# A change to a kernel

A Trainium2 kernel in Tile for eight cores. Each change is traced through the code before it is run; then its result is given, and at the end why.

## The inputs

From the reference program:

~~~python
kernel_name = 'mk_prb_d1_jaxref_r8_5b882e'
~~~

The reference program's inputs, by name, type and shape, before any split over the cores:

~~~text
L0_attn_x: bfloat16 [16, 256, 128]
L0_attn_Wq: bfloat16 [128, 128]
L0_attn_bq: bfloat16 [128]
L0_attn_Wk: bfloat16 [128, 128]
L0_attn_bk: bfloat16 [128]
L0_attn_Wv: bfloat16 [128, 128]
L0_attn_bv: bfloat16 [128]
L0_attn_Wo: bfloat16 [128, 128]
L0_attn_bo: bfloat16 [128]
L0_attn_phase_modulators: bfloat16 [16, 16]
L0_attn_interference_weights: bfloat16 [16]
L0_ffn_gate_w: bfloat16 [8, 128]
L0_ffn_w1: bfloat16 [8, 128, 512]
L0_ffn_b1: bfloat16 [8, 512]
L0_ffn_w2: bfloat16 [8, 512, 128]
L0_ffn_b2: bfloat16 [8, 128]
~~~

## The kernel

This version passes the check below.

~~~python
import numpy as np
import concourse.bass as bass
import concourse.tile as tile
from concourse import mybir
from concourse.masks import make_identity
DT = mybir.dt
ALU = mybir.AluOpType
ACT = mybir.ActivationFunctionType
AX = mybir.AxisListType
BF, F32, I32 = DT.bfloat16, DT.float32, DT.int32
ALL = ("core_a", "core_b", "hbm")
NB, SEQ, EMB = 16, 256, 128
NT = NB * SEQ // 128
WL, HD, HPC = 16, 8, 2
NE, DFF, CAP = 8, 512, 640
NCH = 2
CB = NB // NCH
CT = CB * 2
SCALE = 1.0 / float(np.sqrt(HD))
def input_shard_spec():
    return {
        "L0_attn_Wq": (None, ALL),
        "L0_attn_Wk": (None, ALL),
        "L0_attn_Wv": (None, ALL),
        "L0_attn_bq": (ALL,),
        "L0_attn_bk": (ALL,),
        "L0_attn_phase_modulators": (None, ALL),
    }
def kernel(tc, ins, outs):
    nc = tc.nc
    ins = {k: v[tuple(slice(None) for _ in v.shape)] for k, v in ins.items()}
    V, S, G, PE = nc.vector, nc.scalar, nc.gpsimd, nc.tensor
    x = ins["L0_attn_x"]
    out = outs[0][:, :, :]
    groups = [list(range(8))]
    pid = G.partition_id()
    with (
        tc.sbuf_pool(name="const", bufs=1) as cp,
        tc.sbuf_pool(name="work", bufs=2) as wp,
        tc.sbuf_pool(name="epool", bufs=4) as ep,
        tc.psum_pool(name="ps_s", bufs=3) as ps_s,
        tc.psum_pool(name="ps_pv", bufs=2) as ps_pv,
        tc.psum_pool(name="ps_m", bufs=3) as ps_m,
    ):
        xs = cp.tile([128, NT, EMB], BF, name="xs")
        xv = x.rearrange("b (t p) e -> p (b t) e", p=128)
        for i, (a, b) in enumerate(((0, 4), (4, 10), (10, 16), (16, 24), (24, 32))):
            (nc.sync, nc.scalar)[i % 2].dma_start(out=xs[:, a:b, :], in_=xv[:, a:b, :])
        wqk = cp.tile([128, 128], BF, name="wqk")
        G.memset(wqk[:], 0.0)
        for j, nm in enumerate(("L0_attn_Wq", "L0_attn_Wk")):
            nc.sync.dma_start(
                out=wqk[:, 64 * j : 64 * j + 64].rearrange("p (h c) -> p h c", h=2)[:, :, 0:HD],
                in_=ins[nm].rearrange("e (h d) -> e h d", h=HPC),
            )
        wv = cp.tile([128, HPC * HD], BF, name="wv")
        nc.sync.dma_start(out=wv[:], in_=ins["L0_attn_Wv"][:, :])
        bqk = cp.tile([128, 1], BF, name="bqk")
        G.memset(bqk[:], 0.0)
        for j, nm in enumerate(("L0_attn_bq", "L0_attn_bk")):
            for h in range(HPC):
                nc.sync.dma_start(
                    out=bqk[64 * j + 32 * h : 64 * j + 32 * h + HD, :],
                    in_=ins[nm][h * HD : (h + 1) * HD].unsqueeze(1),
                )
        pm = cp.tile([128, WL, HPC], BF, name="pm")
        nc.scalar.dma_start(out=pm[:], in_=ins["L0_attn_phase_modulators"].unsqueeze(0).broadcast_to([128, WL, HPC]))
        iwb = cp.tile([128, WL], BF, name="iwb")
        nc.scalar.dma_start(out=iwb[:], in_=ins["L0_attn_interference_weights"].unsqueeze(0).broadcast_to([128, WL]))
        xo = cp.tile([128, 4, EMB], BF, name="xo")
        G.dma_start(out=xo[:], in_=x[bass.ds(pid * 2, 2), :, :].rearrange("b (t p) e -> p (b t) e", p=128))
        gw = cp.tile([NE, EMB], BF, name="gw")
        nc.sync.dma_start(out=gw[:], in_=ins["L0_ffn_gate_w"][:, :])
        b1r = cp.tile([32, 128], BF, name="b1r")
        nc.sync.dma_start(out=b1r[:], in_=ins["L0_ffn_b1"].rearrange("e (j f) -> (e j) f", f=128))
        b2r = cp.tile([1, NE, EMB], BF, name="b2r")
        nc.sync.dma_start(out=b2r[:], in_=ins["L0_ffn_b2"].unsqueeze(0))
        bvc = cp.tile([128, 1], BF, name="bvc")
        nc.sync.dma_start(out=bvc[:], in_=ins["L0_attn_bv"].unsqueeze(1))
        bor = cp.tile([1, EMB], BF, name="bor")
        nc.sync.dma_start(out=bor[:], in_=ins["L0_attn_bo"].unsqueeze(0))
        wo = cp.tile([128, EMB], BF, name="wo")
        nc.sync.dma_start(out=wo[:], in_=ins["L0_attn_Wo"][:, :])
        w1s = cp.tile([128, NE, DFF], BF, name="w1s")
        nc.sync.dma_start(out=w1s[:], in_=ins["L0_ffn_w1"].rearrange("e d f -> d e f"))
        w2s = cp.tile([128, NE, 4, EMB], BF, name="w2s")
        for e in range(NE):
            nc.sync.dma_start(out=w2s[:, e], in_=ins["L0_ffn_w2"][e].rearrange("(j p) d -> p j d", p=128))
        ident = cp.tile([128, 128], BF, name="ident")
        make_identity(nc, ident[:])
        identf = cp.tile([128, 128], F32, name="identf")
        make_identity(nc, identf[:])
        ones = cp.tile([128, 128], F32, name="ones")
        G.memset(ones[:], 1.0)
        onesb = cp.tile([128, 128], BF, name="onesb")
        G.memset(onesb[:], 1.0)
        tri = cp.tile([128, 128], BF, name="tri")
        G.memset(tri[:], 1.0)
        G.affine_select(out=tri[:], in_=tri[:], compare_op=ALU.is_ge, fill=0.0, base=0,
                        pattern=[[1, 128]], channel_multiplier=-1)
        lt = cp.tile([128, 8, 8], F32, name="lt")
        G.memset(lt[:], 1.0)
        G.affine_select(out=lt[:], in_=lt[:], compare_op=ALU.is_gt, fill=0.0, base=0,
                        pattern=[[1, 8], [-1, 8]], channel_multiplier=0)
        sel = cp.tile([128, 8], F32, name="sel")
        G.tensor_copy(out=sel[:].unsqueeze(1), in_=lt[:, bass.ds(pid, 1), :])
        epst = cp.tile([128, 1], F32, name="epst")
        G.memset(epst[:], 1e-5)
        ewt = cp.tile([128, NE], F32, name="ewt")
        G.iota(ewt[:], pattern=[[-1, NE]], base=NE, channel_multiplier=0, allow_small_or_imprecise_dtypes=True)
        nf = WL * HPC
        pmf = cp.tile([128, nf], F32, name="pmf")
        V.tensor_copy(out=pmf[:].rearrange("p (h w) -> p w h", h=HPC), in_=pm[:])
        ki = cp.tile([128, nf], I32, name="ki")
        V.tensor_scalar(out=ki[:], in0=pmf[:], scalar1=float(1 / np.pi), scalar2=None, op0=ALU.mult)
        kf = cp.tile([128, nf], F32, name="kf")
        V.tensor_copy(out=kf[:], in_=ki[:])
        PI_HI = 3.140625
        PI_LO = float(np.pi - 3.140625)
        V.scalar_tensor_tensor(out=pmf[:], in0=kf[:], scalar=-PI_HI, in1=pmf[:], op0=ALU.mult, op1=ALU.add)
        V.scalar_tensor_tensor(out=pmf[:], in0=kf[:], scalar=-PI_LO, in1=pmf[:], op0=ALU.mult, op1=ALU.add)
        sn = cp.tile([128, nf], F32, name="sn")
        S.activation(out=sn[:], in_=pmf[:], func=ACT.Sin)
        V.tensor_tensor(out=sn[:], in0=sn[:], in1=sn[:], op=ALU.mult)
        scl = cp.tile([128, nf], F32, name="scl")
        V.tensor_scalar(out=scl[:], in0=sn[:], scalar1=-SCALE, scalar2=SCALE, op0=ALU.mult, op1=ALU.add)
        iw16 = cp.tile([128, WL], F32, name="iw16")
        V.tensor_scalar(out=iw16[:], in0=iwb[:], scalar1=1.0 / WL, scalar2=None, op0=ALU.mult)
        siw = cp.tile([128, 1], F32, name="siw")
        V.tensor_reduce(out=siw[:], in_=iw16[:], axis=AX.X, op=ALU.add)
        def ln_stats(src, n, tag):
            st = wp.tile([128, n, 6], F32, name="st" + tag)
            for t in range(n):
                V.bn_stats(out=st[:, t, :], in_=src[:, t, :])
            sm = wp.tile([128, n], F32, name="sm" + tag)
            V.tensor_tensor(out=sm[:], in0=st[:, :, 1], in1=st[:, :, 4], op=ALU.add)
            df = wp.tile([128, n], F32, name="df" + tag)
            V.tensor_tensor(out=df[:], in0=st[:, :, 1], in1=st[:, :, 4], op=ALU.subtract)
            vs = wp.tile([128, n], F32, name="vs" + tag)
            V.tensor_tensor(out=vs[:], in0=st[:, :, 2], in1=st[:, :, 5], op=ALU.add)
            V.tensor_tensor(out=df[:], in0=df[:], in1=df[:], op=ALU.mult)
            V.scalar_tensor_tensor(out=vs[:], in0=df[:], scalar=32.0, in1=vs[:], op0=ALU.mult, op1=ALU.add)
            lg = wp.tile([128, n], F32, name="lg" + tag)
            S.activation(out=lg[:], in_=vs[:], func=ACT.Ln, scale=1.0 / 128, bias=epst[:])
            rs = wp.tile([128, n], F32, name="rs" + tag)
            S.activation(out=rs[:], in_=lg[:], func=ACT.Exp, scale=-0.5)
            nm = wp.tile([128, n], F32, name="nm" + tag)
            V.scalar_tensor_tensor(out=nm[:], in0=sm[:], scalar=-0.5, in1=rs[:], op0=ALU.mult, op1=ALU.mult)
            return sm, rs, nm
        xnT = cp.tile([128, NT * 128], BF, name="xnT")
        qT = cp.tile([64, NT * 128], BF, name="qT")
        kT = cp.tile([64, NT * 128], BF, name="kT")
        v9 = cp.tile([128, NT, HPC, HD + 1], BF, name="v9")
        G.memset(v9[:], 1.0)
        ssb = [[cp.tile([128, CB, 2, SEQ], F32, name=f"s{h}{c}") for c in range(NCH)] for h in range(HPC)]
        def prologue(t0, t1, first):
            n = t1 - t0
            sm, rs, nm = ln_stats(xs[:, t0:t1, :], n, f"_{n}")
            for g in range(t0, t1, 4):
                xn = wp.tile([128, 4, EMB], BF, name="xn")
                for t in range(4):
                    i = g - t0 + t
                    V.tensor_scalar(out=xn[:, t, :], in0=xs[:, g + t, :], scalar1=rs[:, i : i + 1],
                                    scalar2=nm[:, i : i + 1], op0=ALU.mult, op1=ALU.add)
                pt = ps_m.tile([128, 512], BF, name="mm")
                for t in range(4):
                    PE.transpose(pt[:, 128 * t : 128 * t + 128], xn[:, t, :], ident[:])
                cols = slice(g * 128, g * 128 + 512)
                (S.copy if first else V.tensor_copy)(out=xnT[:, cols], in_=pt[:])
                pq = ps_m.tile([128, 512], F32, name="mm")
                PE.matmul(pq[:], lhsT=wqk[:], rhs=xnT[:, cols], start=True, stop=True)
                V.tensor_scalar(out=qT[:, cols], in0=pq[0:64, :], scalar1=bqk[0:64, :], scalar2=None, op0=ALU.add)
                V.tensor_scalar(out=kT[:, cols], in0=pq[64:128, :], scalar1=bqk[64:128, :], scalar2=None, op0=ALU.add)
                pvv = ps_m.tile([128, 4, HPC, HD], F32, name="mm")
                for t in range(4):
                    PE.matmul(pvv[:, t], lhsT=xnT[:, (g + t) * 128 : (g + t + 1) * 128], rhs=wv[:], start=True, stop=True)
                V.tensor_copy(out=v9[:, g : g + 4, :, 0:HD], in_=pvv[:])
                for b in (g // 2, g // 2 + 1):
                    for h in range(HPC):
                        ps = ps_s.tile([128, 2, SEQ], F32, name="ps")
                        for kt in range(2):
                            PE.matmul(ps[:, kt], lhsT=kT[32 * h : 32 * h + HD, (2 * b + kt) * 128 : (2 * b + kt + 1) * 128],
                                      rhs=qT[32 * h : 32 * h + HD, b * SEQ : (b + 1) * SEQ], start=True, stop=True)
                        V.tensor_copy(out=ssb[h][b // CB][:, b % CB], in_=ps[:])
        base = cp.tile([128, 4, EMB], BF, name="base")
        base_all = cp.tile([128, 8, 4, EMB], BF, name="base_all")
        def moe():
            sm, rs, nm = ln_stats(xo[:], 4, "_o")
            xno = wp.tile([128, 4, EMB], BF, name="xno")
            for t in range(4):
                V.tensor_scalar(out=xno[:, t, :], in0=xo[:, t, :], scalar1=rs[:, t : t + 1],
                                scalar2=nm[:, t : t + 1], op0=ALU.mult, op1=ALU.add)
            yield
            pg = ps_m.tile([128, 512], BF, name="mm")
            PE.transpose(pg[:, 0:NE], gw[:], ident[0:NE, 0:NE])
            PE.transpose(pg[:, 128:160], b1r[:], ident[0:32, 0:32])
            gT = cp.tile([128, NE], BF, name="gT")
            V.tensor_copy(out=gT[:], in_=pg[:, 0:NE])
            b1s = cp.tile([128, 32], F32, name="b1s")
            V.tensor_copy(out=b1s[:], in_=pg[:, 128:160])
            yield
            pt = ps_m.tile([128, 512], BF, name="mm")
            for t in range(4):
                PE.transpose(pt[:, 128 * t : 128 * t + 128], xo[:, t, :], ident[:])
            xoT = cp.tile([128, 512], BF, name="xoT")
            V.tensor_copy(out=xoT[:], in_=pt[:])
            pt2 = ps_m.tile([128, 512], BF, name="mm")
            for t in range(4):
                PE.transpose(pt2[:, 128 * t : 128 * t + 128], xno[:, t, :], ident[:])
            xnoT = cp.tile([128, 512], BF, name="xnoT")
            V.tensor_copy(out=xnoT[:], in_=pt2[:])
            yield
            pl = ps_m.tile([128, 5, NE], F32, name="mm")
            for t in range(4):
                PE.matmul(pl[:, t], lhsT=xoT[:, 128 * t : 128 * t + 128], rhs=gT[:], start=True, stop=True)
            PE.matmul(pl[:, 4], lhsT=onesb[:], rhs=gT[:], start=True, stop=True)
            gs = cp.tile([128, NE], F32, name="gs")
            V.tensor_scalar(out=gs[:], in0=pl[:, 4], scalar1=-0.5, scalar2=None, op0=ALU.mult)
            lgt = cp.tile([128, 4, NE], F32, name="lgt")
            for t in range(4):
                V.scalar_tensor_tensor(out=lgt[:, t], in0=gs[:], scalar=sm[:, t : t + 1], in1=pl[:, t], op0=ALU.mult, op1=ALU.add)
            V.tensor_tensor(out=lgt[:], in0=lgt[:], in1=rs[:].unsqueeze(2).broadcast_to([128, 4, NE]), op=ALU.mult)
            mx = cp.tile([128, 4], F32, name="mx")
            V.tensor_reduce(out=mx[:], in_=lgt[:], axis=AX.X, op=ALU.max)
            mxb = mx[:].unsqueeze(2).broadcast_to([128, 4, NE])
            V.tensor_tensor(out=lgt[:], in0=lgt[:], in1=mxb, op=ALU.subtract)
            yield
            mk = cp.tile([128, 4, NE], F32, name="mk")
            V.scalar_tensor_tensor(out=mk[:], in0=lgt[:], scalar=0.0, in1=ewt[:].unsqueeze(1).broadcast_to([128, 4, NE]),
                                   op0=ALU.is_equal, op1=ALU.mult)
            fm = cp.tile([128, 4], F32, name="fm")
            V.tensor_reduce(out=fm[:], in_=mk[:], axis=AX.X, op=ALU.max)
            mkb = cp.tile([128, 4, NE], BF, name="mkb")
            V.tensor_tensor(out=mkb[:], in0=mk[:], in1=fm[:].unsqueeze(2).broadcast_to([128, 4, NE]), op=ALU.is_equal)
            ex = cp.tile([128, 4, NE], F32, name="ex")
            S.activation(out=ex[:], in_=lgt[:], func=ACT.Exp)
            zz = cp.tile([128, 4], F32, name="zz")
            V.tensor_reduce(out=zz[:], in_=ex[:], axis=AX.X, op=ALU.add)
            pr = cp.tile([128, 4], F32, name="pr")
            V.reciprocal(out=pr[:], in_=zz[:])
            yield
            pc = ps_m.tile([128, 4, NE], F32, name="mm")
            pcs = ps_m.tile([128, NE], F32, name="mm")
            for t in range(4):
                PE.matmul(pcs[:], lhsT=onesb[:], rhs=mkb[:, t], start=(t == 0), stop=(t == 3))
            cnt = cp.tile([128, NE], F32, name="cnt")
            V.tensor_copy(out=cnt[:], in_=pcs[:])
            cnt_all = cp.tile([128, 8, NE], F32, name="cnt_all")
            with tc.collective(replica_groups=groups, shared_outs=[cnt_all[:]], sems=1) as cc:
                inc = cc.remote_dma_broadcast_einops(cnt_all[:], cnt[:], remote_sem=cc.sems[0], repeat="R p f -> S p R f")
                cc.wait_inc(cc.sems[0], inc, acquire=[cnt_all[:]])
            for t in range(4):
                for t2 in range(t + 1):
                    PE.matmul(pc[:, t], lhsT=(tri if t2 == t else onesb)[:], rhs=mkb[:, t2], start=(t2 == 0), stop=(t2 == t))
            rk = cp.tile([128, 4, NE], F32, name="rk")
            V.tensor_copy(out=rk[:], in_=pc[:])
            yield
            off = cp.tile([128, 8, NE], F32, name="off")
            V.tensor_tensor(out=off[:], in0=cnt_all[:], in1=sel[:].unsqueeze(2).broadcast_to([128, 8, NE]), op=ALU.mult)
            offs = cp.tile([128, NE], F32, name="offs")
            V.tensor_reduce(out=offs[:], in_=off[:].rearrange("p r e -> p e r"), axis=AX.X, op=ALU.add)
            V.tensor_tensor(out=rk[:], in0=rk[:], in1=offs[:].unsqueeze(1).broadcast_to([128, 4, NE]), op=ALU.add)
            gate = cp.tile([128, 4, NE], F32, name="gate")
            V.scalar_tensor_tensor(out=gate[:], in0=rk[:], scalar=CAP + 0.5, in1=mkb[:], op0=ALU.is_lt, op1=ALU.mult)
            V.tensor_tensor(out=gate[:], in0=gate[:], in1=pr[:].unsqueeze(2).broadcast_to([128, 4, NE]), op=ALU.mult)
            yield
            bvr = cp.tile([128, 128], BF, name="bvr")
            V.tensor_scalar(out=bvr[:], in0=onesb[:], scalar1=bvc[:], scalar2=None, op0=ALU.mult)
            pb = ps_m.tile([128, 2, EMB], F32, name="mm")
            PE.matmul(pb[:, 0], lhsT=bvr[:], rhs=wo[:], start=True, stop=True)
            PE.matmul(pb[:, 1], lhsT=onesb[0:1, :], rhs=bor[:], start=True, stop=True)
            crow = cp.tile([128, EMB], F32, name="crow")
            V.tensor_scalar(out=crow[:], in0=pb[:, 0], scalar1=siw[:], scalar2=None, op0=ALU.mult)
            V.tensor_tensor(out=crow[:], in0=crow[:], in1=pb[:, 1], op=ALU.add)
            acc = cp.tile([128, 4, EMB], F32, name="macc")
            V.tensor_tensor(out=acc[:], in0=xo[:], in1=crow[:].unsqueeze(1).broadcast_to([128, 4, EMB]), op=ALU.add)
            yield
            for e in range(NE):
                hts = []
                for j in range(4):
                    ph = ps_m.tile([128, 512], F32, name="mm")
                    PE.matmul(ph[:], lhsT=w1s[:, e, 128 * j : 128 * j + 128], rhs=xnoT[:], start=True, stop=True)
                    ht = wp.tile([128, 512], BF, name=f"ht{j}")
                    V.tensor_scalar(out=ht[:], in0=ph[:], scalar1=b1s[:, 4 * e + j : 4 * e + j + 1], scalar2=0.0,
                                    op0=ALU.add, op1=ALU.max)
                    hts.append(ht)
                    if j == 1:
                        yield
                yield
                py = ps_m.tile([128, 4, EMB], F32, name="mm")
                PE.matmul(py[:], lhsT=onesb[0:1, :], rhs=b2r[:, e, :].unsqueeze(1).broadcast_to([1, 4, EMB]), start=True, stop=False)
                for t in range(4):
                    for j in range(4):
                        PE.matmul(py[:, t], lhsT=hts[j][:, 128 * t : 128 * t + 128], rhs=w2s[:, e, j], start=False,
                                  stop=(t == 3 and j == 3))
                for t in range(4):
                    dst = base if e == NE - 1 else acc
                    V.scalar_tensor_tensor(out=dst[:, t], in0=py[:, t], scalar=gate[:, t, e : e + 1], in1=acc[:, t],
                                           op0=ALU.mult, op1=ALU.add)
                yield
            with tc.collective(replica_groups=groups, shared_outs=[base_all[:]], sems=1) as cc:
                inc = cc.remote_dma_broadcast_einops(base_all[:], base[:], remote_sem=cc.sems[0], repeat="R p t f -> S p R t f")
                cc.wait_inc(cc.sems[0], inc, acquire=[base_all[:]])
            yield
        comb = cp.tile([128, NCH, CT, HPC, HD], BF, name="comb")
        combT = cp.tile([16, NT * 128], BF, name="combT")
        combA = cp.tile([128, NT * 128], BF, name="combA")
        mit = moe()
        def pump():
            next(mit, None)
        prologue(0, 4, True)
        prologue(4, CT, False)
        done2 = [CT]
        for c in range(NCH):
            for h in range(HPC):
                acc = wp.tile([128, CT, HD], F32, name="acc")
                for w in range(WL):
                    E = ep.tile([128, CB, 2, SEQ], BF, name="E")
                    sc = scl[:, h * WL + w : h * WL + w + 1]
                    pieces = ((0, 2), (2, CB)) if (c == 0 and h == 0 and w < 2) else ((0, CB),)
                    for a, b in pieces:
                        S.activation(out=E[:, a:b], in_=ssb[h][c][:, a:b], func=ACT.Exp, scale=sc)
                    pv = ps_pv.tile([128, CT, HD + 1], F32, name="pv")
                    for b in range(CB):
                        for qt in range(2):
                            for kt in range(2):
                                PE.matmul(pv[:, 2 * b + qt], lhsT=E[:, b, kt, 128 * qt : 128 * qt + 128],
                                          rhs=v9[:, 2 * (c * CB + b) + kt, h, :], start=(kt == 0), stop=(kt == 1))
                    r = wp.tile([128, CT], F32, name="r")
                    V.reciprocal(out=r[:], in_=pv[:, :, HD])
                    p = acc if w == 0 else wp.tile([128, CT, HD], F32, name="p")
                    V.scalar_tensor_tensor(out=p[:], in0=pv[:, :, 0:HD], scalar=iw16[:, w : w + 1],
                                           in1=r[:].unsqueeze(2).broadcast_to([128, CT, HD]), op0=ALU.mult, op1=ALU.mult)
                    if w == WL - 1:
                        G.tensor_tensor(out=comb[:, c, :, h, :], in0=acc[:], in1=p[:], op=ALU.add)
                    elif w:
                        G.tensor_tensor(out=acc[:], in0=acc[:], in1=p[:], op=ALU.add)
                    if c == 0 and h == 0 and w < 4:
                        prologue(CT + 4 * w, CT + 4 * w + 4, False)
                    else:
                        pump()
            for g in range(0, CT, 4):
                pt = ps_m.tile([16, 512], BF, name="mm")
                for t in range(4):
                    PE.transpose(pt[:, 128 * t : 128 * t + 128], comb[:, c, g + t].rearrange("p h d -> p (h d)"), ident[:])
                V.tensor_copy(out=combT[:, (c * CT + g) * 128 : (c * CT + g + 4) * 128], in_=pt[:])
        for _ in mit:
            pass
        with tc.collective(replica_groups=groups, shared_outs=[combA[:]], sems=1) as cc:
            inc = cc.remote_dma_broadcast_einops(combA[:], combT[:], remote_sem=cc.sems[0], repeat="R p f -> S (R p) f")
            cc.wait_inc(cc.sems[0], inc, acquire=[combA[:]])
        ov = out.rearrange("b (t p) e -> p (b t) e", p=128)
        bav = base_all[:].rearrange("p r t e -> p (r t) e")
        for g in range(0, NT, 4):
            po = ps_m.tile([128, 4, EMB], F32, name="mm")
            for t in range(4):
                PE.matmul(po[:, t], lhsT=combA[:, (g + t) * 128 : (g + t + 1) * 128], rhs=wo[:], start=True, stop=True)
            ot = wp.tile([128, 4, EMB], BF, name="ot")
            V.tensor_tensor(out=ot[:], in0=po[:], in1=bav[:, g : g + 4, :], op=ALU.add)
            (nc.sync, nc.scalar)[(g // 4) % 2].dma_start(out=ov[:, g : g + 4, :], in_=ot[:])
~~~

## The check

Each version is built for the chip and then run in the instruction-level simulator with its race detector on. The run must end, and the outputs must be finite and agree with the reference within bounds. A version can fail by a data race, a semaphore race, a deadlock, NaN or inf, wrong values, a read of memory that it has not written, or a refusal by the build. The simulator fills memory that was never written with NaN and refuses most reads of bytes that still belong to an earlier tile. Tile gives a tile its slot at its first write; tiles of one tag take their slots in the order in which the code first writes them, while other ready work may be reordered; a deadlock over slots is found when the kernel is built.

## Change 1, to the kernel above

~~~diff
--- before.py
+++ after.py
@@ -13,9 +13,10 @@
 NT = NB * SEQ // 128
 WL, HD, HPC = 16, 8, 2
 NE, DFF, CAP = 8, 512, 640
-NCH = 2
-CB = NB // NCH
+CB = 8
 CT = CB * 2
+PIECES = ((0, 0, 2), (0, 2, 8), (1, 0, 8), (0, 8, 16), (1, 8, 14), (1, 14, 16))
+SENDS = {2: (0, 8), 4: (8, 14), 5: (14, 16)}
 SCALE = 1.0 / float(np.sqrt(HD))
 def input_shard_spec():
     return {
@@ -104,8 +105,6 @@
                         pattern=[[1, 8], [-1, 8]], channel_multiplier=0)
         sel = cp.tile([128, 8], F32, name="sel")
         G.tensor_copy(out=sel[:].unsqueeze(1), in_=lt[:, bass.ds(pid, 1), :])
-        epst = cp.tile([128, 1], F32, name="epst")
-        G.memset(epst[:], 1e-5)
         ewt = cp.tile([128, NE], F32, name="ewt")
         G.iota(ewt[:], pattern=[[-1, NE]], base=NE, channel_multiplier=0, allow_small_or_imprecise_dtypes=True)
         nf = WL * HPC
@@ -140,10 +139,18 @@
             V.tensor_tensor(out=vs[:], in0=st[:, :, 2], in1=st[:, :, 5], op=ALU.add)
             V.tensor_tensor(out=df[:], in0=df[:], in1=df[:], op=ALU.mult)
             V.scalar_tensor_tensor(out=vs[:], in0=df[:], scalar=32.0, in1=vs[:], op0=ALU.mult, op1=ALU.add)
-            lg = wp.tile([128, n], F32, name="lg" + tag)
-            S.activation(out=lg[:], in_=vs[:], func=ACT.Ln, scale=1.0 / 128, bias=epst[:])
+            V.tensor_scalar(out=vs[:], in0=vs[:], scalar1=1.0 / 128, scalar2=1e-5, op0=ALU.mult, op1=ALU.add)
+            yi = wp.tile([128, n], I32, name="yi" + tag)
+            V.tensor_scalar(out=yi[:], in0=vs[:].bitcast(I32), scalar1=1, scalar2=None, op0=ALU.arith_shift_right)
+            V.tensor_scalar(out=yi[:], in0=yi[:], scalar1=-1.0, scalar2=float(0x5F3759DF), op0=ALU.mult, op1=ALU.add)
             rs = wp.tile([128, n], F32, name="rs" + tag)
-            S.activation(out=rs[:], in_=lg[:], func=ACT.Exp, scale=-0.5)
+            y = yi[:].bitcast(F32)
+            for it in range(3):
+                t = wp.tile([128, n], F32, name="nt" + tag)
+                V.scalar_tensor_tensor(out=t[:], in0=y, scalar=-0.5, in1=y, op0=ALU.mult, op1=ALU.mult)
+                V.tensor_tensor(out=t[:], in0=t[:], in1=vs[:], op=ALU.mult)
+                V.scalar_tensor_tensor(out=rs[:], in0=t[:], scalar=1.5, in1=y, op0=ALU.add, op1=ALU.mult)
+                y = rs[:]
             nm = wp.tile([128, n], F32, name="nm" + tag)
             V.scalar_tensor_tensor(out=nm[:], in0=sm[:], scalar=-0.5, in1=rs[:], op0=ALU.mult, op1=ALU.mult)
             return sm, rs, nm
@@ -152,7 +159,7 @@
         kT = cp.tile([64, NT * 128], BF, name="kT")
         v9 = cp.tile([128, NT, HPC, HD + 1], BF, name="v9")
         G.memset(v9[:], 1.0)
-        ssb = [[cp.tile([128, CB, 2, SEQ], F32, name=f"s{h}{c}") for c in range(NCH)] for h in range(HPC)]
+        ssb = [cp.tile([128, NB, 2, SEQ], F32, name=f"s{h}") for h in range(HPC)]
         def prologue(t0, t1, first):
             n = t1 - t0
             sm, rs, nm = ln_stats(xs[:, t0:t1, :], n, f"_{n}")
@@ -181,7 +188,7 @@
                         for kt in range(2):
                             PE.matmul(ps[:, kt], lhsT=kT[32 * h : 32 * h + HD, (2 * b + kt) * 128 : (2 * b + kt + 1) * 128],
                                       rhs=qT[32 * h : 32 * h + HD, b * SEQ : (b + 1) * SEQ], start=True, stop=True)
-                        V.tensor_copy(out=ssb[h][b // CB][:, b % CB], in_=ps[:])
+                        V.tensor_copy(out=ssb[h][:, b], in_=ps[:])
         base = cp.tile([128, 4, EMB], BF, name="base")
         base_all = cp.tile([128, 8, 4, EMB], BF, name="base_all")
         def moe():
@@ -302,59 +309,61 @@
                 inc = cc.remote_dma_broadcast_einops(base_all[:], base[:], remote_sem=cc.sems[0], repeat="R p t f -> S p R t f")
                 cc.wait_inc(cc.sems[0], inc, acquire=[base_all[:]])
             yield
-        comb = cp.tile([128, NCH, CT, HPC, HD], BF, name="comb")
-        combT = cp.tile([16, NT * 128], BF, name="combT")
-        combA = cp.tile([128, NT * 128], BF, name="combA")
+        comb = cp.tile([128, NT, HPC, HD], BF, name="comb")
         mit = moe()
-        def pump():
-            next(mit, None)
-        prologue(0, 4, True)
-        prologue(4, CT, False)
-        done2 = [CT]
-        for c in range(NCH):
-            for h in range(HPC):
-                acc = wp.tile([128, CT, HD], F32, name="acc")
-                for w in range(WL):
-                    E = ep.tile([128, CB, 2, SEQ], BF, name="E")
-                    sc = scl[:, h * WL + w : h * WL + w + 1]
-                    pieces = ((0, 2), (2, CB)) if (c == 0 and h == 0 and w < 2) else ((0, CB),)
-                    for a, b in pieces:
-                        S.activation(out=E[:, a:b], in_=ssb[h][c][:, a:b], func=ACT.Exp, scale=sc)
-                    pv = ps_pv.tile([128, CT, HD + 1], F32, name="pv")
-                    for b in range(CB):
-                        for qt in range(2):
-                            for kt in range(2):
-                                PE.matmul(pv[:, 2 * b + qt], lhsT=E[:, b, kt, 128 * qt : 128 * qt + 128],
-                                          rhs=v9[:, 2 * (c * CB + b) + kt, h, :], start=(kt == 0), stop=(kt == 1))
-                    r = wp.tile([128, CT], F32, name="r")
-                    V.reciprocal(out=r[:], in_=pv[:, :, HD])
-                    p = acc if w == 0 else wp.tile([128, CT, HD], F32, name="p")
-                    V.scalar_tensor_tensor(out=p[:], in0=pv[:, :, 0:HD], scalar=iw16[:, w : w + 1],
-                                           in1=r[:].unsqueeze(2).broadcast_to([128, CT, HD]), op0=ALU.mult, op1=ALU.mult)
-                    if w == WL - 1:
-                        G.tensor_tensor(out=comb[:, c, :, h, :], in0=acc[:], in1=p[:], op=ALU.add)
-                    elif w:
-                        G.tensor_tensor(out=acc[:], in0=acc[:], in1=p[:], op=ALU.add)
-                    if c == 0 and h == 0 and w < 4:
-                        prologue(CT + 4 * w, CT + 4 * w + 4, False)
-                    else:
-                        pump()
-            for g in range(0, CT, 4):
-                pt = ps_m.tile([16, 512], BF, name="mm")
-                for t in range(4):
-                    PE.transpose(pt[:, 128 * t : 128 * t + 128], comb[:, c, g + t].rearrange("p h d -> p (h d)"), ident[:])
-                V.tensor_copy(out=combT[:, (c * CT + g) * 128 : (c * CT + g + 4) * 128], in_=pt[:])
-        for _ in mit:
-            pass
-        with tc.collective(replica_groups=groups, shared_outs=[combA[:]], sems=1) as cc:
-            inc = cc.remote_dma_broadcast_einops(combA[:], combT[:], remote_sem=cc.sems[0], repeat="R p f -> S (R p) f")
-            cc.wait_inc(cc.sems[0], inc, acquire=[combA[:]])
         ov = out.rearrange("b (t p) e -> p (b t) e", p=128)
         bav = base_all[:].rearrange("p r t e -> p (r t) e")
-        for g in range(0, NT, 4):
-            po = ps_m.tile([128, 4, EMB], F32, name="mm")
-            for t in range(4):
-                PE.matmul(po[:, t], lhsT=combA[:, (g + t) * 128 : (g + t + 1) * 128], rhs=wo[:], start=True, stop=True)
-            ot = wp.tile([128, 4, EMB], BF, name="ot")
-            V.tensor_tensor(out=ot[:], in0=po[:], in1=bav[:, g : g + 4, :], op=ALU.add)
-            (nc.sync, nc.scalar)[(g // 4) % 2].dma_start(out=ov[:, g : g + 4, :], in_=ot[:])
+        def finish(b0, b1):
+            n = 2 * (b1 - b0)
+            cT = cp.tile([16, n * 128], BF, name=f"cT{b0}")
+            cA = cp.tile([128, n * 128], BF, name=f"cA{b0}")
+            for g in range(0, n, 4):
+                pt = ps_m.tile([16, 512], BF, name="mm")
+                for t in range(4):
+                    PE.transpose(pt[:, 128 * t : 128 * t + 128], comb[:, 2 * b0 + g + t].rearrange("p h d -> p (h d)"), ident[:])
+                V.tensor_copy(out=cT[:, g * 128 : (g + 4) * 128], in_=pt[:])
+            with tc.collective(replica_groups=groups, shared_outs=[cA[:]], sems=1) as cc:
+                inc = cc.remote_dma_broadcast_einops(cA[:], cT[:], remote_sem=cc.sems[0], repeat="R p f -> S (R p) f")
+                cc.wait_inc(cc.sems[0], inc, acquire=[cA[:]])
+            for g in range(0, n, 4):
+                po = ps_m.tile([128, 4, EMB], F32, name="mm")
+                for t in range(4):
+                    PE.matmul(po[:, t], lhsT=cA[:, (g + t) * 128 : (g + t + 1) * 128], rhs=wo[:], start=True, stop=True)
+                ot = wp.tile([128, 4, EMB], BF, name="ot")
+                V.tensor_tensor(out=ot[:], in0=po[:], in1=bav[:, 2 * b0 + g : 2 * b0 + g + 4, :], op=ALU.add)
+                nc.sync.dma_start(out=ov[:, 2 * b0 + g : 2 * b0 + g + 4, :], in_=ot[:])
+        prologue(0, 4, True)
+        for i, (h, b0, b1) in enumerate(PIECES):
+            nb = b1 - b0
+            acc = wp.tile([128, CT, HD], F32, name="acc")[:, 0 : 2 * nb]
+            for w in range(WL):
+                E = ep.tile([128, CB, 2, SEQ], BF, name="E")
+                S.activation(out=E[:, 0:nb], in_=ssb[h][:, b0:b1], func=ACT.Exp, scale=scl[:, h * WL + w : h * WL + w + 1])
+                pv = ps_pv.tile([128, CT, HD + 1], F32, name="pv")[:, 0 : 2 * nb]
+                for b in range(nb):
+                    for qt in range(2):
+                        for kt in range(2):
+                            PE.matmul(pv[:, 2 * b + qt], lhsT=E[:, b, kt, 128 * qt : 128 * qt + 128],
+                                      rhs=v9[:, 2 * (b0 + b) + kt, h, :], start=(kt == 0), stop=(kt == 1))
+                r = wp.tile([128, CT], F32, name="r")[:, 0 : 2 * nb]
+                V.reciprocal(out=r, in_=pv[:, :, HD])
+                p = acc if w == 0 else wp.tile([128, CT, HD], F32, name="p")[:, 0 : 2 * nb]
+                V.scalar_tensor_tensor(out=p, in0=pv[:, :, 0:HD], scalar=iw16[:, w : w + 1],
+                                       in1=r.unsqueeze(2).broadcast_to([128, 2 * nb, HD]), op0=ALU.mult, op1=ALU.mult)
+                if w == WL - 1:
+                    G.tensor_tensor(out=comb[:, 2 * b0 : 2 * b1, h, :], in0=acc, in1=p, op=ALU.add)
+                elif w:
+                    G.tensor_tensor(out=acc, in0=acc, in1=p, op=ALU.add)
+                if i == 0 and w in (0, 2, 4):
+                    t0 = 4 + 2 * w
+                    prologue(t0, t0 + 4, False)
+                elif i == 2 and w in (0, 2, 4, 6):
+                    t0 = 16 + 2 * w
+                    prologue(t0, t0 + 4, False)
+                elif i:
+                    next(mit, None)
+            if i in SENDS:
+                if i == 5:
+                    for _ in mit:
+                        pass
+                finish(*SENDS[i])
~~~

### Trace

1. The diff, in order.
- Constants: `NCH` goes and `CB = 8` stays, so CT = 16. `PIECES` lists six (head, b0, b1) pieces and `SENDS` maps pieces 2, 4 and 5 to batch ranges.
- `epst` goes. `ln_stats` replaces Ln and Exp by VectorE arithmetic, with new tags `yi` and `nt`.
- `ssb` becomes two tiles of all 16 batches, indexed `[h][:, b]`. `comb` loses its chunk axis.
- `combT`/`combA` become `cT{b0}`/`cA{b0}` inside `finish`, with one collective per send and the output projection inside it.
- The main loop runs over pieces, with prologue calls at i = 0 and i = 2 and `next(mit, None)` elsewhere.

2. Removed names. Does any printed line still use `NCH`, `epst`, `combT`, `combA`, `pump` or `done2`? `NCH` fed CB, ssb, comb and the old loop, and all of these are rewritten. `epst` fed only the Ln bias. Nothing dangles.

3. Arithmetic in `ln_stats`. `vs` becomes var + 1e-5 by `scalar1=1.0 / 128, scalar2=1e-5`, the argument the Ln had. `yi` takes the bits shifted right by one. The Trainium skill says raw-bit mode keeps logical shifts exact; its arithmetic shift reaches this positive pattern with the same result. Next comes −yi + 0x5F3759DF. The Trainium skill says the Vector ALU is fp32 and exact only below 2^24, so this integer near 1.6e9 loses its low bits: a spacing of 128 at most, a relative error in the guess of about 1e-5, which Newton removes. Each trip forms t = −0.5·y·y, then t·vs, then (t + 1.5)·y. Trip 0 reads `yi` as F32, trips 1 and 2 read `rs` and write it in place element for element. A guess some 3% off falls to fp32 rounding by trip 2. The values hold.

4. Prologue coverage. `prologue(0, 4, True)` fills batches 0 and 1 before piece 0 reads `ssb[0][:, 0:2]`. At i = 0, w = 0, 2, 4 gives t0 = 4, 8, 12, that is tiles 4 to 16, batches 2 to 7. Piece 1 reads 2:8 and piece 2 reads 0:8, both already written. At i = 2, w = 0, 2, 4, 6 gives t0 = 16, 20, 24, 28, tiles to 32, batches 8 to 15. Pieces 3, 4 and 5 read 8:16, 8:14 and 14:16, all written in program order. `v9` for tiles 2·(b0 + b) + kt follows the same order.

5. Piece loop shapes. For nb = 2, 6 and 8, the slices of acc, pv, r and p are 4, 12 and 16 wide. `E[:, 0:nb]` is written by the activation and the matmuls read b < nb only. pv is 16·9·4 = 576 bytes, in one bank. `comb[:, 2 * b0 : 2 * b1, h, :]` gets 4, 12 or 16 columns. Do the sends have both heads? Send 2 covers 0:8: head 0 from pieces 0 and 1, head 1 from piece 2. Send 4 covers 8:14: head 0 from piece 3, head 1 from piece 4. Send 5 covers 14:16: pieces 3 and 5. `comb` is complete for each.

6. `finish` shapes. n = 16, 12, 4, each a multiple of 4. cT and cA widths are 2048, 1536 and 512 columns, summing to the old 4096, so space is unchanged. ssb is 2 × 32 KiB against 4 × 16 KiB earlier. The output slices 0:16, 16:28, 28:32 cover every tile once.

7. `finish` reads one more buffer: `in1=bav[:, 2 * b0 + g : 2 * b0 + g + 4, :]`, a view of `base_all`. The only printed writer of `base_all` is the last collective of `moe`, `remote_dma_broadcast_einops(base_all[:], base[:], ...)`. In the earlier version `for _ in mit: pass` ran before any such read. Now that drain sits under `if i == 5:`. Is the generator past its collective when send 2 is issued?

8. Segments of `moe`, counted by its yields. After xno 1, after b1s 2, after xnoT 3, after the max subtraction 4, after `pr` 5, after `rk` 6, after `gate` 7, after `acc` 8. Each expert yields three times: at j == 1, after the j loop, after the accumulation. Eight experts give 24, so the yield closing e = 7 is number 32. The `base_all` collective lies between yields 32 and 33, so the 33rd `next` emits it.

9. Calls to `next` before send 2. At i = 0, `elif i:` is false: w = 0, 2, 4 go to the prologue and the other trips do nothing, so 0. At i = 1, neither prologue branch matches: w = 0..15 gives 16. At i = 2, w = 0, 2, 4, 6 go to the prologue, leaving w = 1, 3, 5 and 7 to 15: 12. The total is 28. Then `if i in SENDS` holds for i = 2 and i is not 5, so `finish(0, 8)` runs at once.

10. State at 28 calls: 8 + 18 = 26 closes expert 5, so two yields into expert 6. Its second layer, all of expert 7, the final write of `base` and the broadcast are still to be emitted. The first `finish` trip, g = 0, emits `V.tensor_tensor` on `bav[:, 0:4, :]`, and g = 4, 8, 12 read up to tile 16.

11. Could Tile's ordering repair this? Tile tracks dependences from the order in which the code issues accesses. The reads precede the write in that order, so the later collective is a write after a read and is held behind them; the reads have no producer. `base_all` has no write, and hence no slot, at that moment. Moving the collective ahead would break that dependence. The condition holds on every schedule and on all eight cores.

12. Sends 4 and 5. By the end of i = 3 the calls total 44, beyond 33, so those reads follow the write. Only send 2 is affected. The collectives are issued in the same order on each core, and no `mm` tile of `moe` is live across a yield, so slots raise no separate cycle.

13. Weighing. The arithmetic, shapes and coverage hold. The certain fault is the read of `base_all` 5 calls before its writer exists. It should show as a read of memory never written; NaN in the output would be the consequence if that read were let through, and a builder objection to an unwritten tile is a smaller possibility. The forecast is a failure by unwritten memory.

Verdict before the run: it reads memory that it has not written, or goes out of bounds (chance of passing: 3 in 100).

### Result

The version read memory that it had not written, or went out of bounds.

~~~text
concourse.bass_interp.WorkerFailure: Worker process crashed during simulation: 1 (exit code 1), 2 (exit code 1), 3 (exit code 1), 4 (exit code 1), 5 (exit code 1), 6 (exit code 1), 7 (exit code 1), 8 (exit code 1)
Worker 1 raised RuntimeError: Attempt to read data for sbuf tensor base_all_210 (id: 43) accessed memory that's uninitialized
(The other workers' errors are in this exception's `raised`, and on stderr.)
~~~

## Trying a fix

Steps 9 to 11 found this fault. The `base_all` of the message is what `bav` views, and `finish(0, 8)` reads it after 28 of the 33 `next` calls. A repair must emit the rest of `moe` before the first send; draining `mit` before every send supplies it.

~~~diff
--- before.py
+++ after.py
@@ -364,6 +364,5 @@
                     next(mit, None)
             if i in SENDS:
-                if i == 5:
-                    for _ in mit:
-                        pass
+                for _ in mit:
+                    pass
                 finish(*SENDS[i])
~~~

At i = 2 the drain emits the last layers, `base` and its broadcast before `finish(0, 8)`, so every read of `bav` follows `wait_inc` on `base_all`. Later calls of `next(mit, None)` and later drains find an empty generator and do nothing. No tile is added and no `mm` tile crosses a yield. The remaining risk is a fault the first one hid, such as the integer steps on `yi` or the three smaller broadcasts; both look sound. Chance of passing: 88 in 100.

The patched version passed the check.

The patched version passed; it was not run on a chip. It cures the fault: the broadcast into `base_all` is now traced before any read of `bav`. The try's "must emit the rest of `moe` before the first send" is too strong: a drain in `finish` just before its projection loop would also precede those reads. The patch gives up interleaving the last 5 `next` steps with the trips of piece 3.

## Why change 1 failed

`finish(0, 8)` reads `base_all` through `bav` before `moe` has emitted the broadcast that writes it. By default `wait_inc` executes nothing, and this core's later accesses of the `acquire=` buffers wait for its count. A read traced before the collective gets no wait. The unconditional `for _ in mit:` ahead of the only output loop gave that order before the change.

A chip would be harmed as well (not run): by the code, the first send would add whatever bytes lay in SBUF to tiles 0 to 15 of the output.

The trace in hindsight. Steps 7 to 11 decided it and hold on a recount, as do step 12's 44 calls by the end of piece 3. The message settles step 13's doubt between this read, a NaN and a builder objection: the build went through and the read was refused. Step 11's "on all eight cores" fits eight crashed workers, though only worker 1's error is printed. The trace named no second fault; the pass of the patched version bears out, for the simulator, its closings on the Newton root and the piece coverage.

To carry over. Where a generator emits the write of a buffer that other code reads, count the `next` calls made before the first read: without a drain they must outnumber the yields that precede the write.
